# A change to a kernel

A Trainium2 kernel in raw Bass. Each change is traced through the code before it is run; then its result is given, and at the end why.

## The inputs

From the reference program:

~~~python
kernel_name = 'mk_metaformer_d2_conv_nchw256_r4_a414dd'
~~~

The reference program's inputs, by name, type and shape:

~~~text
x: float32 [8, 64, 16, 16]
L0_conv_w_off: float32 [27, 64, 3, 3]
L0_conv_b_off: float32 [27]
L0_conv_w: float32 [64, 64, 3, 3]
L0_conv_b: float32 [64]
L0_conv_gamma: float32 [64]
L0_conv_beta: float32 [64]
L0_conv_run_mean: float32 [64]
L0_conv_run_var: float32 [64]
L0_ffn_U_i: float32 [64, 64]
L0_ffn_V_i: float32 [64, 64]
L0_ffn_b_i: float32 [64]
L0_ffn_U_f: float32 [64, 64]
L0_ffn_V_f: float32 [64, 64]
L0_ffn_b_f: float32 [64]
L0_ffn_U_c: float32 [64, 64]
L0_ffn_V_c: float32 [64, 64]
L0_ffn_b_c: float32 [64]
L0_ffn_U_o: float32 [64, 64]
L0_ffn_V_o: float32 [64, 64]
L0_ffn_b_o: float32 [64]
L1_conv_offset_w: float32 [27, 64, 3, 3]
L1_conv_offset_b: float32 [27]
L1_conv_dcn_w: float32 [64, 64, 3, 3]
L1_ffn_router_w: float32 [8, 64]
L1_ffn_w1: float32 [8, 682, 64]
L1_ffn_w2: float32 [8, 64, 682]
L1_ffn_w3: float32 [8, 682, 64]
~~~

## The kernel

This version passes the check below. Parts that the changes do not touch are left out, as marked.

~~~python
from contextlib import ExitStack
import concourse.bass as bass
from concourse import mybir
F32 = mybir.dt.float32
F16 = mybir.dt.float16
I32 = mybir.dt.int32
ALU = mybir.AluOpType
ACT = mybir.ActivationFunctionType
AX = mybir.AxisListType
B, C, H, W = 8, 64, 16, 16
T = H * W
BQ = B // 2
COLS = BQ * T
P = 2 * C
TAPS = 9
OFF = 3 * TAPS
PW = W + 2
PADN = PW * PW
NP = 6
KG = 3
MATS = 2 * TAPS * 2
TG = 4
NG = MATS // TG
LAG = 4
NEXT = LAG - 1
TL = 5
RING = 3
SR = 6
SSCALE = 1024.0
ZTOP = 8
STEPS = H * W
CHUNK = 256
E = 8
HID = 682
FT = HID // 128
REST = HID % 128
PAIRS = E // 2
PT = 2 * FT + 1
PH = PT * 128
# ... lines 40 to 42 left out
PAIRK = 2 * PH // CHUNK + W2B * C // CHUNK
MAX0 = 4
POWER = MAX0 + W13K + W2K
SPLIT = (POWER + 16, POWER + 30 + 2 * PAIRK)
MLAG = 3
MR = 4
KTOP = 14
XSCALE = 256.0
ZSCALE = 2.0 ** (ZTOP - KTOP) / XSCALE
WTOP = 14
HSCALE = 2.0 ** 15 / (2 * C) ** 2
NCH = 4
CH = B * T // NCH
JJ = CH // 128
def build(nc, x, consts, conv_w, conv_b, sample_w, bn, lstm_u, lstm_v, lstm_b, router, w13, w2, out):
    with ExitStack() as ctx:
        def sb(name, shape, dt=F32):
            return ctx.enter_context(nc.sbuf_tensor(name, shape, dt))
        def sem(name):
            return ctx.enter_context(nc.semaphore(name))
        bank = [ctx.enter_context(nc.psum_tensor(f"bank{i}", [P, 512], F32)) for i in range(8)]
        tent_c = sb("tent_c", [P, 2, 2, TAPS, 16])
        ident = sb("ident", [P, P])
# ... lines 66 to 91 left out
        cmax = sb("cmax", [P, 2])
        cpow = sb("cpow", [1, 3, 2])
        csc = sb("csc", [P, 2, 2])
        ores = sb("ores", [P, T])
        lu = sb("lu", [P, 2, 192])
        lv = sb("lv", [C, 192])
        lb = sb("lb", [1, 192])
        ones = sb("ones", [1, 128])
        hr = sb("hr", [C, 2 * W, B])
        scan_io = sb("scan_io", [C, 2 * B * 3 + 8])
        cell = bank[7][0:C, 0:B * 3].rearrange("p (b k) -> p b k", k=3)
        scan_add = scan_io[:, 0:24]
        scan_mul = scan_io[:, 26:50]
        scan_one = scan_io[:, 0:52].rearrange("p (a n) -> p a n", a=2)[:, :, 0:24] \
            .rearrange("p a (b k) -> p a b k", k=3)[:, :, :, 1]
        scan_ig = scan_io[:, 0:56].rearrange("p (a n) -> p a n", a=2)[:, :, 0:24] \
            .rearrange("p a (b k) -> p a b k", k=3)[:, :, :, 0]
        scan_hc = scan_add.rearrange("p (b k) -> p b k", k=3)[:, :, 2]
        tcell = sb("tcell", [C, B])
        tog = sb("tog", [C, B])
        hup = sb("hup", [P, 2, BQ, W])
        rw = sb("rw", [P, 2 * E])
        wmax = sb("wmax", [P, 2])
        wpart = sb("wpart", [P, W13K + W2K])
        wpow = sb("wpow", [1, 3, 2])
        wsc = sb("wsc", [P, 8])
        w13s = sb("w13s", [P, PAIRS, 2 * PH])
        wh = [sb(f"wh{q}", [P, 2 * PH], F16) for q in range(2)]
# ... lines 120 to 123 left out
        def over(t, at, shape, dt=F32):
            n = 1
            for size in shape[1:]:
                n *= size
            flat = t.rearrange("p a b c -> p (a b c)")
            if dt == F16:
                return flat[:, at:at + n // 2].bitcast(F16)
            return flat[:, at:at + n]
        epsc = sb("epsc", [P, 3])
        dev = sb("dev", [P, 16])
# ... lines 134 to 140 left out
            .rearrange("p (u n) -> p u n", u=MR)
        hl = zw[1][:, :, :, :, :].rearrange("p a b c d -> p (a b c d)")[:, 0:MR * 512] \
            .rearrange("p (u n) -> p u n", u=MR)
        gt = xc[:, :].rearrange("p (k g e) -> p k g e", k=8, e=E)
        small = spare[:, 0:128].rearrange("p (k g) -> p k g", k=8)
        g1 = spare[:, 128:256].rearrange("p (j h e) -> p j h e", j=8, h=2)
        ge = spare[:, 256:320].rearrange("p (q j h k) -> p q j h k", q=2, j=8, h=2)
        def place(p, g):
            return (NG * p + g) % SR
        S = {}
        def s(name):
            if name not in S:
                S[name] = sem(name)
            return S[name]
        for l in range(2):
            for n in ("pads", "flat", "taps", "conv_done", "om_sb", "omt_ps", "omt_sb", "z_ps", "z_act",
                      "z_dve", "sig", "tent", "st_ready", "tr_done", "s_high", "s_low", "sz_done",
                      "dist", "far", "tents", "osb", "out_ps", "out_sb", "res"):
                s(f"c{l}_{n}")
        for l in range(4):
            for n in ("mean", "xc", "sq", "var", "sd", "rs", "rb", "rt", "xn"):
                s(f"n{l}_{n}")
        for n in ("ld_const", "ld_mean", "ld_x", "ld_conv", "ld_lstm", "ld_w13", "ld_late", "ld_w2",
                  "zero", "bn_a", "bn_d",
                  "c_max", "c_tr", "c_pow", "c_bc", "c_scale",
                  "w_part", "w_max", "w_tr", "w_pow", "w_bc", "w_scale", "w_fac", "w_high", "w_split", "w_stored", "l_scaled",
                  "l_gi", "l_o", "l_act", "l_oact", "l_c", "l_tc", "l_h", "l_hc", "l_up", "l_res", "l_init",
                  "m_w0", "m_w1", "m_high", "m_scaled", "m_parts", "m_log", "m_max", "m_exp", "m_sm", "m_ge",
                  "m_h", "m_silu", "m_hid", "m_hh", "m_hl", "m_zero", "m_y", "m_acc", "m_sum", "m_tr",
                  "m_out", "st_out"):
            s(n)
        def pixels(t, p0, p1, b4):
            return t[p0:p1, bass.ts(b4, T)]
        block = ctx.enter_context(nc.Block())
        @block.sync
        def _(sp):
# ... lines 177 to 188 left out
            sp.dma_start(lu[:, :, :], lstm_u).then_inc(s("ld_lstm"), 16)
            sp.dma_start(lv[:, :], lstm_v).then_inc(s("ld_lstm"), 16)
            sp.dma_start(lb[:, :], lstm_b).then_inc(s("ld_lstm"), 16)
            sp.dma_start(rw[:, :], router).then_inc(s("ld_late"), 16)
# ... lines 193 to 197 left out
            def parts(q):
                kept = w13s[:, 2 + q, :].bitcast(F16).rearrange("p (k n) -> p k n", k=2)
                kept2 = w2f[:, 2 + q, :, :].rearrange("p a c -> p (a c)").bitcast(F16)
                used2 = w2p[q][:, :, :, :].rearrange("p a k c -> p (a k c)")
                return ((kept[:, 0, :], wh[q][:, :]), (kept[:, 1, :], wl[q][:, :]), (kept2, used2))
            for q in range(2):
                sp.wait_ge(s("w_split"), q + 1)
                for kept, used in parts(q):
                    sp.dma_start(kept, used).then_inc(s("w_stored"), 16)
            for q in range(2):
                sp.wait_ge(s("w_stored"), 96)
                sp.wait_ge(s("m_h"), 2 * NCH * PT * (q + 1))
                sp.wait_ge(s("m_y"), NCH * (q + 1))
                for kept, used in parts(q):
                    sp.dma_start(used, kept).then_inc(s(f"m_w{q}"), 16)
            for q in range(2):
                sp.wait_ge(s("m_out"), q + 1)
# ... lines 215 to 220 left out
        def _(pe):
            def norm(l, ready, middle=None, end=None):
                for wait_sem, v in ready:
                    pe.wait_ge(s(wait_sem), v)
                for j in range(2):
                    nc.tensor.matmul(bank[j][:, :], mean_w[:, :], xs[:, j * 512:j * 512 + 512],
                                     start=True, stop=True).then_inc(s(f"n{l}_mean"), 1)
                for j in range(8):
                    if j % 4 == 0:
                        pe.wait_ge(s(f"n{l}_sq"), j // 4 + 1)
                    mm = nc.tensor.matmul(bank[2][:, 2 * j:2 * j + 2], sq[:, j * 128:j * 128 + 128],
                                          mean_w[:, 0:P:C], start=(j == 0), stop=True, skip_group_check=True)
                mm.then_inc(s(f"n{l}_var"), 1)
                if middle:
                    middle()
                pe.wait_ge(s(f"n{l}_rb"), 1)
                for j in range(8):
                    mm = nc.tensor.transpose(bank[j // 4][:, j % 4 * 128:j % 4 * 128 + 128],
                                             sq[:, j * 128:j * 128 + 128], ident[:, :])
                    if j % 4 == 3:
                        mm.then_inc(s(f"n{l}_rt"), 1)
                if end:
                    end()
# ... lines 244 to 258 left out
                def turn_offsets(m):
                    pe.wait_ge(s(c + "om_sb"), m + 1)
                    for t in range(2):
                        mm = nc.tensor.transpose(bank[0][:, 256 + t * OFF:256 + (t + 1) * OFF],
                                                 om[:, t * 128:t * 128 + 128], ident[0:OFF, 0:OFF])
                    mm.then_inc(s(c + "omt_ps"), 1)
                def taps(m, half):
                    p = m % 2
                    pe.wait_ge(s(c + "flat"), 2 * m + 2)
                    if m + half > 0:
                        pe.wait_ge(s(c + "z_dve"), 4 * m + 2 * half)
                    src = flat[p][:, half * 128:half * 128 + 128]
                    for j, k0, k1 in ((0, 0, TL), (1, TL, TAPS)):
                        for part in range(2):
                            mm = nc.tensor.matmul(bank[1 + j][:, 0:(k1 - k0) * C], src,
                                                  samp[l][:, part, k0 * C:k1 * C],
                                                  start=(part == 0), stop=(part == 1))
                        mm.then_inc(s(c + "z_ps"), 1)
                def turn_weights(m, g):
                    last = TG * g + TG - 1
                    pe.wait_ge(s(c + "st_ready"), 6 * m + last // (2 * KG) + 1)
                    if NG * m + g >= RING:
                        pe.wait_ge(s(c + "s_low"), NG * m + g - RING + 1)
                    for k in range(TG):
                        t, tap, half = (TG * g + k) // 18, (TG * g + k) % 18 // 2, k % 2
                        mm = nc.tensor.transpose(bank[3 + g % RING][:, k * 128:k * 128 + 128],
                                                 st[m % 2][:, t, tap, half * 128:half * 128 + 128], ident[:, :])
                    mm.then_inc(s(c + "tr_done"), 1)
# ... lines 287 to 303 left out
                def turn(i):
                    pe.wait_ge(s(c + "osb"), i + 1)
                    if i > 0:
                        pe.wait_ge(s(c + "out_sb"), i)
                    for t in range(2):
                        for k in range(2):
                            mm = nc.tensor.matmul(bank[7][:, t * 128:t * 128 + 128],
                                                  osb[:, t, k, :, :].rearrange("p h c -> p (h c)"), ident[:, :],
                                                  start=(t == 0 and k == 0), stop=(k == 1), skip_group_check=True)
                    mm.then_inc(s(c + "out_ps"), 1)
# ... lines 314 to 344 left out
            def turn_max():
                pe.wait_ge(s("c_max"), 2)
                for k in range(2):
                    nc.tensor.transpose(bank[3][0:1, k * 128:k * 128 + 128], cmax[:, k:k + 1], ident[:, :])\
                        .then_inc(s("c_tr"), 1)
            def spread():
                pe.wait_ge(s("l_init"), 1)
                pe.wait_ge(s("c_pow"), 3)
                nc.tensor.matmul(bank[3][:, 256:258], ones[:, :], cpow[:, 2, :], start=True, stop=True)\
                    .then_inc(s("c_bc"), 1)
            norm(0, [("ld_x", 32)], turn_max, spread)
            pe.wait_ge(s("ld_conv"), 16 * 5)
            pe.wait_ge(s("n0_xn"), 2)
            conv(0)
            def gates_x(r, k):
                q = r % 2
                gate, part = k // 3, k % 3
                lo = (C, 0, 2 * C)[gate]
                bk, col = (bank[5 + q], 0) if gate == 2 else (bank[3 + q], gate * 128)
                if part == 0:
                    nc.tensor.matmul(bk[0:C, col:col + 128], lb[:, lo:lo + C], ones[:, :],
                                     start=(gate != 1), stop=False, skip_group_check=True)
                else:
                    hf = part - 1
                    rhs = xn[:, :].rearrange("p (b t) -> p b t", b=BQ)[:, :, r * W:r * W + W]
                    nc.tensor.matmul(bk[0:C, col + hf * C:col + hf * C + C], lu[:, hf, lo:lo + C], rhs,
                                     start=False, stop=False, skip_group_check=True)
            def biases():
                pe.wait_ge(s("ld_lstm"), 16 * 3)
                pe.wait_ge(s("l_init"), 3)
                pe.wait_ge(s("l_scaled"), 4)
                for gate in range(3):
                    gates_x(0, 3 * gate)
            norm(1, [("c0_res", BQ)], biases)
            pe.wait_ge(s("n1_xn"), 2)
            def largest_weights():
                pe.wait_ge(s("w_max"), 2)
                for k in range(2):
                    nc.tensor.transpose(bank[0][0:1, k * 128:k * 128 + 128], wmax[:, k:k + 1], ident[:, :])\
                        .then_inc(s("w_tr"), 1)
            def spread_scales():
                pe.wait_ge(s("w_pow"), 3)
                nc.tensor.matmul(bank[1][:, 0:2], ones[:, :], wpow[:, 2, :], start=True, stop=True)\
                    .then_inc(s("w_bc"), 1)
            for k in range(9):
                if k % 3 > 0:
                    gates_x(0, k)
            for n in range(STEPS):
                r, t = n // W, n % W
                pe.wait_ge(s("l_h"), n + 1)
                prev = hr[:, (n - 1) % (2 * W), :]
                both = bank[3 + r % 2][0:C, 0:256].rearrange("p (k b t) -> p k t b", k=2, t=W)
                go = bank[5 + r % 2][0:C, 0:128].rearrange("p (b t) -> p t b", t=W)[:, t, :]
                nc.tensor.matmul(both[:, 0, t, :], lv[:, C:2 * C], prev, start=False, stop=True,
                                 skip_group_check=True)
                nc.tensor.matmul(both[:, 1, t, :], lv[:, 0:C], prev, start=False, stop=True,
                                 skip_group_check=True).then_inc(s("l_gi"), 1)
                nc.tensor.matmul(go, lv[:, 2 * C:3 * C], prev, start=False, stop=True,
                                 skip_group_check=True).then_inc(s("l_o"), 1)
                if n == POWER + 2:
                    largest_weights()
                elif n == POWER + 7:
                    spread_scales()
                if 3 <= t < 12 and r + 1 < H:
                    gates_x(r + 1, t - 3)
            pe.wait_ge(s("ld_late"), 32)
            norm(2, [("l_res", H)])
            pe.wait_ge(s("n2_xn"), 2)
            conv(1)
            norm(3, [("c1_res", BQ)])
            for j in range(8):
                if j % 4 == 0:
                    pe.wait_ge(s("n3_xn"), j // 4 + 1)
                mm = nc.tensor.matmul(bank[6][:, j * 16:j * 16 + 16], xn[:, j * 128:j * 128 + 128], rw[:, :],
                                      start=(j == 0), stop=True, skip_group_check=True)
            mm.then_inc(s("m_log"), 1)
            pe.wait_ge(s("m_parts"), 2)
            U = 2 * NCH * PT
            with pe.Fori(0, PAIRS // 2) as i:
                def first(u):
                    q, ch, k0 = u // (NCH * PT), u // PT % NCH, u % PT * 128
                    tok = slice(ch * CH, ch * CH + CH)
                    if u % (NCH * PT) == 0:
                        pe.wait_ge(s(f"m_w{q}"), 48 * i + 48)
                    pe.wait_ge(s("m_hid"), U * i + u + 1)
                    for k in range(2):
                        col = k * PH + k0
                        bk = bank[2 * k + u % 2]
                        nc.tensor.matmul(bk[:, :], wh[q][:, col:col + 128], xp[:, tok], start=True, stop=False)
                        nc.tensor.matmul(bk[:, :], wl[q][:, col:col + 128], xp[:, tok], start=False, stop=True)\
                            .then_inc(s("m_h"), 1)
                def second(u):
# ... lines 437 to 464 left out
        def _(act):
            act.dma_start(mean_w[:, :], consts[:, 0:P]).then_inc(s("ld_mean"), 16)
            act.dma_start(ident[:, :], consts[:, P:2 * P]).then_inc(s("ld_mean"), 16)
            def norm(l, eps, following):
                nc.scalar.preload_act_table(ACT.Sqrt)
                for j in range(2):
                    col = slice(j * 512, j * 512 + 512)
                    act.wait_ge(s(f"n{l}_xc"), j + 1)
                    nc.scalar.activation(sq[:, col], xc[:, col], ACT.Square).then_inc(s(f"n{l}_sq"), 1)
                act.wait_ge(s(f"n{l}_var"), 1)
                nc.scalar.activation(dev[:, :], bank[2][:, 0:16], ACT.Sqrt, bias=epsc[:, eps:eps + 1])\
                    .then_inc(s(f"n{l}_sd"), 1)
                nc.scalar.preload_act_table(following)
            def conv(l):
                c = f"c{l}_"
                def pads(m):
                    p, b4 = m % 2, m // 2
                    own, other = C * p, C * (1 - p)
                    if m > 1:
                        act.wait_ge(s(c + "conv_done"), m - 1)
                    src = pixels(xn, own, own + C, b4).rearrange("c (y x) -> c y x", x=W)
                    for lo, x0 in ((own, 1), (other, 0)):
                        dst = pad[p][lo:lo + C, :].rearrange("c (y x) -> c y x", x=PW)
                        nc.scalar.copy(dst[:, 1:1 + H, x0:x0 + W], src).then_inc(s(c + "pads"), 1)
                def offsets(m):
                    act.wait_ge(s(c + "conv_done"), m + 1)
                    nc.scalar.activation(om[:, :], bank[0][0:OFF, 0:T], ACT.Identity,
                                         bias=convb[:, l:l + 1]).then_inc(s(c + "om_sb"), 1)
                def turned(m):
                    p = m % 2
                    if m > 1:
                        act.wait_ge(s(c + "tent"), m - 1)
                    act.wait_ge(s(c + "omt_ps"), m + 1)
                    nc.scalar.copy(omt[p][:, :, :].rearrange("p t k -> p (t k)"), bank[0][:, 256:256 + 2 * OFF])\
                        .then_inc(s(c + "omt_sb"), 1)
                    act.wait_ge(s(c + "omt_sb"), m + 1)
                    nc.scalar.activation(sig[p][:, :, :], omt[p][:, :, 2 * TAPS:OFF], ACT.Sigmoid)\
                        .then_inc(s(c + "sig"), 1)
                def tents(m):
                    act.wait_ge(s(c + "dist"), m + 1)
                    nc.scalar.activation(far[:, :, :, :], dist[:, :, :, :], ACT.Abs).then_inc(s(c + "far"), 1)
                    act.wait_ge(s(c + "far"), m + 1)
                    if m > 1:
                        act.wait_ge(s(c + "st_ready"), 6 * (m - 1))
                    nc.scalar.activation(tent[m % 2][:, :, :, :], far[:, :, :, :], ACT.Relu, scale=-1.0,
                                         bias=epsc[:, 2:3]).then_inc(s(c + "tents"), 1)
                def taps(m, half):
                    for j, k0, k1 in ((0, 0, TL), (1, TL, TAPS)):
                        act.wait_ge(s(c + "z_ps"), 4 * m + 2 * half + j + 1)
                        nc.scalar.activation(zw[m % 2][:, half, k0:k1, 0, :],
                                             bank[1 + j][:, 0:(k1 - k0) * C].rearrange("p (k c) -> p k c", c=C),
                                             ACT.Copy, scale=ZSCALE).then_inc(s(c + "z_act"), 1)
                def high(m, g):
                    act.wait_ge(s(c + "tr_done"), NG * m + g + 1)
                    if NG * m + g >= SR:
                        act.wait_ge(s(c + "sz_done"), NG * m + g - SR + 1)
                    nc.scalar.activation(shi[:, place(m % 2, g), :, :].rearrange("p k n -> p (k n)"),
                                         bank[3 + g % RING][:, :], ACT.Copy, scale=SSCALE)\
                        .then_inc(s(c + "s_high"), 1)
                def summed(i):
                    act.wait_ge(s(c + "sz_done"), NG * (2 * i + 2))
                    if i > 0:
                        act.wait_ge(s(c + "out_ps"), i)
                    for p in range(2):
                        ins = nc.scalar.copy(osb[:, :, :, p, :],
                                             bank[6][:, p * 256:p * 256 + 256]
                                             .rearrange("p (t k c) -> p t k c", t=2, k=2))
                    ins.then_inc(s(c + "osb"), 1)
                def result(i):
                    act.wait_ge(s(c + "out_ps"), i + 1)
                    if i > 0:
                        act.wait_ge(s(c + "res"), i)
                    if l == 0:
                        nc.scalar.activation(ores[:, :], bank[7][:, 0:T], ACT.Relu, scale=bnw[:, 0:1],
                                             bias=bnw[:, 4:5]).then_inc(s(c + "out_sb"), 1)
                    else:
                        nc.scalar.activation(ores[:, :], bank[7][:, 0:T], ACT.Copy, scale=csc[:, 1, 1:2])\
                            .then_inc(s(c + "out_sb"), 1)
# ... lines 543 to 584 left out
            conv(0)
            norm(1, 1, ACT.Tanh)
            def high_part(k):
                e, c = (2, 3, 0, 1)[k // PAIRK], k % PAIRK
                q = e % 2
                if k == 0:
                    act.wait_ge(s("w_scale"), 2)
                if k == 2 * PAIRK:
                    act.wait_ge(s("w_stored"), 96)
                if c < 2 * PH // CHUNK:
                    col = slice(c * CHUNK, c * CHUNK + CHUNK)
                    nc.scalar.activation(wh[q][:, col], w13s[:, e, col], ACT.Copy, scale=wsc[:, 0:1])\
                        .then_inc(s("w_high"), 1)
                else:
                    a = (c - 2 * PH // CHUNK) * (CHUNK // C)
                    row = slice(a, a + CHUNK // C)
                    nc.scalar.activation(w2p[q][:, row, 0, :], w2f[:, e, row, :], ACT.Copy, scale=wsc[:, 1:2])\
                        .then_inc(s("w_high"), 1)
            def lift(r, hf):
                if r >= 2:
                    act.wait_ge(s("l_res"), r - 1)
                nc.scalar.activation(hup[C * hf:C * hf + C, r % 2, :, :],
                                     hr[:, r % 2 * W:r % 2 * W + W, BQ * hf:BQ * hf + BQ].rearrange("p t b -> p b t"),
                                     ACT.Copy, scale=0.5).then_inc(s("l_up"), 1)
            act.wait_ge(s("l_init"), 3)
            for n in range(STEPS):
                r, t = n // W, n % W
                both = bank[3 + r % 2][0:C, 0:256].rearrange("p (k b t) -> p k t b", k=2, t=W)[:, :, t, :]
                go = bank[5 + r % 2][0:C, 0:128].rearrange("p (b t) -> p t b", t=W)[:, t, :]
                act.wait_ge(s("l_gi"), n + 1)
                nc.scalar.activation(scan_ig, both, ACT.Tanh).then_inc(s("l_act"), 1)
                act.wait_ge(s("l_o"), n + 1)
                nc.scalar.activation(tog[:, :], go, ACT.Tanh).then_inc(s("l_oact"), 1)
                act.wait_ge(s("l_c"), n + 1)
                nc.scalar.activation(tcell[:, :], cell[:, :, 2], ACT.Tanh, scale=0.5).then_inc(s("l_tc"), 1)
                if r > 0 and 1 <= t <= 2:
                    lift(r - 1, t - 1)
                for part in range(2):
                    if SPLIT[part] <= n < SPLIT[part] + 2 * PAIRK:
                        high_part(2 * PAIRK * part + n - SPLIT[part])
            act.wait_ge(s("l_h"), STEPS + 1)
            for hf in range(2):
                lift(H - 1, hf)
# ... lines 628 to 639 left out
            U = 2 * NCH * PT
            with act.Fori(0, PAIRS // 2) as i:
                def high(u):
                    act.wait_ge(s("m_hid"), U * i + u + 3)
                    nc.scalar.copy(hh[:, u % MR, :], hid[:, u % MR, :]).then_inc(s("m_hh"), 1)
# ... lines 645 to 652 left out
        def _(gp):
# ... lines 654 to 658 left out
            def conv(l):
                c = f"c{l}_"
                def outer(m):
                    p = m % 2
                    gp.wait_ge(s(c + "tents"), m + 1)
                    gp.wait_ge(s(c + "tent"), m + 1)
                    if m > 1:
                        gp.wait_ge(s(c + "tr_done"), NG * (m - 1))
                    for t in range(2):
                        for k in range(0, TAPS, KG):
                            ty = tent[p][:, t, k:k + KG, :].unsqueeze(3).broadcast_to([P, KG, 16, 16])
                            tx = tentx[p][:, t, k:k + KG, :].unsqueeze(2).broadcast_to([P, KG, 16, 16])
                            nc.gpsimd.tensor_tensor(
                                st[p][:, t, k:k + KG, :].rearrange("p k (y x) -> p k y x", x=16), ty, tx, ALU.mult)\
                                .then_inc(s(c + "st_ready"), 1)
                def add(i):
                    gp.wait_ge(s(c + "out_sb"), i + 1)
                    nc.gpsimd.tensor_tensor(pixels(xs, 0, P, i), pixels(xs, 0, P, i), ores[:, :], ALU.add)\
                        .then_inc(s(c + "res"), 1)
                for m in range(B):
                    outer(m)
                    if m % 2 == 1 and m > 1:
                        add((m - 3) // 2)
                add(BQ - 1)
# ... lines 683 to 701 left out
            U = 2 * NCH * PT
# ... lines 703 to 708 left out
        def _(dve):
            def norm(l, first=None, second=None):
                for j in range(2):
                    col = slice(j * 512, j * 512 + 512)
                    dve.wait_ge(s(f"n{l}_mean"), j + 1)
                    nc.vector.tensor_tensor(xc[:, col], xs[:, col], bank[j][:, :], ALU.subtract)\
                        .then_inc(s(f"n{l}_xc"), 1)
                if first:
                    first()
                dve.wait_ge(s(f"n{l}_sd"), 1)
                nc.vector.reciprocal(dev[:, :], dev[:, :]).then_inc(s(f"n{l}_rs"), 1)
                dve.wait_ge(s(f"n{l}_rs"), 1)
                nc.vector.tensor_copy(sq[:, :].rearrange("p (k c) -> p k c", c=C),
                                      dev[:, :].unsqueeze(2).broadcast_to([P, 16, C])).then_inc(s(f"n{l}_rb"), 1)
                if second:
                    second()
                for j in range(2):
                    col = slice(j * 512, j * 512 + 512)
                    dve.wait_ge(s(f"n{l}_rt"), j + 1)
                    nc.vector.tensor_tensor(xn[:, col], xc[:, col], bank[j][:, :], ALU.mult)\
                        .then_inc(s(f"n{l}_xn"), 1)
            def conv(l):
                c = f"c{l}_"
                def flats(m):
                    p, b4 = m % 2, m // 2
                    own, other = C * p, C * (1 - p)
                    if m > 1:
                        dve.wait_ge(s(c + "z_ps"), 4 * (m - 1))
                    whole = pixels(xn, own, own + C, b4)
                    nc.vector.tensor_scalar(flat[p][own:own + C, :], whole, XSCALE, None, ALU.mult)\
                        .then_inc(s(c + "flat"), 1)
                    dve.wait_ge(s(c + "flat"), 2 * m + 1)
                    nc.vector.scalar_tensor_tensor(out=flat[p][other:other + C, :], in0=whole, scalar=XSCALE,
                                                   in1=flat[p][own:own + C, :], op0=ALU.mult, op1=ALU.subtract)\
                        .then_inc(s(c + "flat"), 1)
                def tap_images(m, half):
                    for j, k0, k1 in ((0, 0, TL), (1, TL, TAPS)):
                        dve.wait_ge(s(c + "z_act"), 4 * m + 2 * half + j + 1)
                        nc.vector.scalar_tensor_tensor(
                            out=zw[m % 2][:, half, k0:k1, 1, :],
                            in0=bank[1 + j][:, 0:(k1 - k0) * C].rearrange("p (k c) -> p k c", c=C),
                            scalar=ZSCALE, in1=zw[m % 2][:, half, k0:k1, 0, :],
                            op0=ALU.mult, op1=ALU.subtract).then_inc(s(c + "z_dve"), 1)
                def distances(m):
                    dve.wait_ge(s(c + "omt_sb"), m + 1)
                    if m > 0:
                        dve.wait_ge(s(c + "far"), m)
                    shift = omt[m % 2][:, :, 0:2 * TAPS].unsqueeze(3).broadcast_to([P, 2, 2 * TAPS, 16])
                    nc.vector.tensor_tensor(dist[:, :, :, :], tent_c[:, :, :, :, :].rearrange("p t a k n -> p t (a k) n"),
                                            shift, ALU.add).then_inc(s(c + "dist"), 1)
                def weighted(m):
                    p = m % 2
                    dve.wait_ge(s(c + "tents"), m + 1)
                    dve.wait_ge(s(c + "sig"), m + 1)
                    nc.vector.tensor_tensor(tentx[p][:, :, :, :], tent[p][:, :, TAPS:2 * TAPS, :],
                                            sig[p][:, :, :].unsqueeze(3).broadcast_to([P, 2, TAPS, 16]), ALU.mult)\
                        .then_inc(s(c + "tent"), 1)
                def low(m, g):
                    dve.wait_ge(s(c + "s_high"), NG * m + g + 1)
                    nc.vector.scalar_tensor_tensor(out=slo[:, place(m % 2, g), :, :].rearrange("p k n -> p (k n)"),
                                                   in0=bank[3 + g % RING][:, :], scalar=SSCALE,
                                                   in1=shi[:, place(m % 2, g), :, :].rearrange("p k n -> p (k n)"),
                                                   op0=ALU.mult, op1=ALU.subtract).then_inc(s(c + "s_low"), 1)
# ... lines 772 to 794 left out
            def largest():
                dve.wait_ge(s("ld_conv"), 80)
                dve.wait_ge(s("ld_late"), 32)
                for l in range(2):
                    nc.vector.tensor_reduce(cmax[:, l:l + 1], samw[l][:, :], AX.X,
                                            ALU.max, apply_absolute_value=True).then_inc(s("c_max"), 1)
            def power(name, pw, src, top):
                dve.wait_ge(s(f"{name}_tr"), 2)
                nc.vector.reduce_max(pw[:, 0, :], src[0:1, 0:256].rearrange("p (k n) -> p k n", k=2), AX.X)\
                    .then_inc(s(f"{name}_pow"), 1)
                dve.wait_ge(s(f"{name}_pow"), 1)
                nc.vector.tensor_scalar(pw[:, 1, :], pw[:, 0, :], 2.0 ** -100, 2.0 ** -top, ALU.max, ALU.mult)\
                    .then_inc(s(f"{name}_pow"), 1)
                dve.wait_ge(s(f"{name}_pow"), 2)
                nc.vector.tensor_scalar(pw[:, 2, :].bitcast(I32), pw[:, 1, :].bitcast(I32), 0x7F800000, None,
                                        ALU.bitwise_and).then_inc(s(f"{name}_pow"), 1)
            nc.vector.memset(ones[:, :], 1.0).then_inc(s("l_init"), 1)
            nc.vector.memset(scan_io[:, :], 0.0).then_inc(s("l_init"), 1)
            dve.wait_ge(s("l_init"), 2)
            nc.vector.memset(scan_one, 1.0).then_inc(s("l_init"), 1)
            nc.vector.memset(hr[:, 2 * W - 1, :], 0.0).then_inc(s("l_h"), 1)
            norm(0, largest, lambda: power("c", cpow, bank[3], KTOP))
            dve.wait_ge(s("c_bc"), 1)
            nc.vector.reciprocal(csc[:, :, 0], bank[3][:, 256:258]).then_inc(s("c_scale"), 1)
            nc.vector.tensor_scalar(csc[:, :, 1], bank[3][:, 256:258], 2.0 ** (KTOP - ZTOP) / SSCALE, None,
                                    ALU.mult).then_inc(s("c_scale"), 1)
            def split_taps(l):
                dve.wait_ge(s("c_scale"), 2)
                nc.vector.tensor_scalar(samp[l][:, 0, :], samw[l][:, :], csc[:, l, 0:1], None, ALU.mult)\
                    .then_inc(s(f"c{l}_taps"), 1)
                dve.wait_ge(s(f"c{l}_taps"), 1)
                nc.vector.scalar_tensor_tensor(out=samp[l][:, 1, :], in0=samw[l][:, :], scalar=csc[:, l, 0:1],
                                               in1=samp[l][:, 0, :], op0=ALU.mult, op1=ALU.subtract)\
                    .then_inc(s(f"c{l}_taps"), 1)
            dve.wait_ge(s("bn_a"), 1)
            nc.vector.reciprocal(bnw[:, 1:2], bnw[:, 0:1]).then_inc(s("bn_d"), 1)
            dve.wait_ge(s("bn_d"), 1)
            nc.vector.tensor_tensor(bnw[:, 2:3], bnw[:, 1:2], bnp[:, 0:1], ALU.mult).then_inc(s("bn_d"), 1)
            nc.vector.tensor_tensor(bnw[:, 3:4], bnp[:, 4:5], bnp[:, 2:3], ALU.subtract).then_inc(s("bn_d"), 1)
            dve.wait_ge(s("bn_d"), 3)
            nc.vector.tensor_tensor(bnw[:, 5:6], bnw[:, 3:4], bnw[:, 2:3], ALU.mult).then_inc(s("bn_d"), 1)
            dve.wait_ge(s("bn_d"), 4)
            nc.vector.tensor_tensor(bnw[:, 4:5], bnw[:, 5:6], bnp[:, 1:2], ALU.add).then_inc(s("bn_d"), 1)
            dve.wait_ge(s("c_scale"), 2)
            nc.vector.tensor_tensor(bnw[:, 0:1], bnw[:, 2:3], csc[:, 0, 1:2], ALU.mult).then_inc(s("bn_d"), 1)
            dve.wait_ge(s("ld_const"), 32)
            conv(0)
            norm(1)
            def largest_part(k):
                if k == 0:
                    dve.wait_ge(s("ld_w13"), 16 * 2 * PAIRS)
                    dve.wait_ge(s("ld_w2"), 16 * PAIRS)
                if k < W13K:
                    part = w13s[:, :, :].rearrange("p e n -> p (e n)")[:, k * CHUNK:k * CHUNK + CHUNK]
                else:
                    part = w2f[:, :, :, :].rearrange("p e a c -> p (e a c)")
                    part = part[:, (k - W13K) * CHUNK:(k - W13K) * CHUNK + CHUNK]
                nc.vector.tensor_reduce(wpart[:, k:k + 1], part, AX.X, ALU.max, apply_absolute_value=True)\
                    .then_inc(s("w_part"), 1)
            def scales(k):
                if k < 2:
                    dve.wait_ge(s("w_part"), W13K + W2K)
                    part = wpart[:, 0:W13K] if k == 0 else wpart[:, W13K:W13K + W2K]
                    nc.vector.reduce_max(wmax[:, k:k + 1], part, AX.X).then_inc(s("w_max"), 1)
                elif k == 4:
                    power("w", wpow, bank[0], WTOP)
                elif k == 9:
                    dve.wait_ge(s("w_bc"), 1)
                    nc.vector.tensor_copy(wsc[:, 2:4], bank[1][:, 0:2]).then_inc(s("w_scale"), 1)
                elif k == 10:
                    nc.vector.reciprocal(wsc[:, 0:2], bank[1][:, 0:2]).then_inc(s("w_scale"), 1)
                elif k == 11:
                    dve.wait_ge(s("w_scale"), 2)
                    nc.vector.tensor_scalar(wsc[:, 4:5], wsc[:, 2:3], 1 / XSCALE, None, ALU.mult)\
                        .then_inc(s("w_fac"), 1)
                elif k == 12:
                    nc.vector.tensor_scalar(wsc[:, 5:6], wsc[:, 0:1], HSCALE / XSCALE / 4.0 ** WTOP, None, ALU.mult)\
                        .then_inc(s("w_fac"), 1)
                elif k == 13:
                    nc.vector.scalar_tensor_tensor(out=wsc[:, 6:7], in0=wsc[:, 2:3], scalar=4.0 ** WTOP / HSCALE,
                                                   in1=wsc[:, 2:3], op0=ALU.mult, op1=ALU.mult)\
                        .then_inc(s("w_fac"), 1)
                elif k == 14:
                    dve.wait_ge(s("w_fac"), 3)
                    nc.vector.tensor_tensor(wsc[:, 7:8], wsc[:, 6:7], wsc[:, 3:4], ALU.mult).then_inc(s("w_fac"), 1)
            def low_part(k):
                e, c = (2, 3, 0, 1)[k // PAIRK], k % PAIRK
                q = e % 2
                dve.wait_ge(s("w_high"), k + 1)
                if c < 2 * PH // CHUNK:
                    col = slice(c * CHUNK, c * CHUNK + CHUNK)
                    nc.vector.scalar_tensor_tensor(out=wl[q][:, col], in0=w13s[:, e, col], scalar=wsc[:, 0:1],
                                                   in1=wh[q][:, col], op0=ALU.mult, op1=ALU.subtract)
                else:
                    a = (c - 2 * PH // CHUNK) * (CHUNK // C)
                    row = slice(a, a + CHUNK // C)
                    ins = nc.vector.scalar_tensor_tensor(out=w2p[q][:, row, 1, :], in0=w2f[:, e, row, :],
                                                         scalar=wsc[:, 1:2], in1=w2p[q][:, row, 0, :],
                                                         op0=ALU.mult, op1=ALU.subtract)
                    if c == PAIRK - 1 and k < 2 * PAIRK:
# ... lines 895 to 898 left out
            def residual(r):
                dve.wait_ge(s("l_up"), 2 * (r + 1))
                row = slice(r * W, r * W + W)
                nc.vector.tensor_tensor(xsv[:, :, row], xsv[:, :, row], hup[:, r % 2, :, :], ALU.add)\
                    .then_inc(s("l_res"), 1)
            dve.wait_ge(s("l_init"), 3)
            for n in range(STEPS):
                r, t = n // W, n % W
                if n > 0:
                    dve.wait_ge(s("l_hc"), n)
                dve.wait_ge(s("l_act"), n + 1)
                nc.vector.tensor_tensor_scan(cell[:, :, :].rearrange("p b k -> p (b k)"),
                                             scan_mul, scan_add, 0.0, ALU.mult, ALU.add).then_inc(s("l_c"), 1)
                dve.wait_ge(s("l_oact"), n + 1)
                dve.wait_ge(s("l_tc"), n + 1)
                nc.vector.scalar_tensor_tensor(out=hr[:, n % (2 * W), :], in0=tog[:, :], scalar=1.0, in1=tcell[:, :],
                                               op0=ALU.add, op1=ALU.mult).then_inc(s("l_h"), 1)
                if n < STEPS - 1:
                    dve.wait_ge(s("l_h"), n + 2)
                    nc.vector.scalar_tensor_tensor(out=scan_hc, in0=hr[:, n % (2 * W), :], scalar=0.5,
                                                   in1=cell[:, :, 2], op0=ALU.mult, op1=ALU.mult)\
                        .then_inc(s("l_hc"), 1)
                if r > 0 and t == 4:
                    residual(r - 1)
                if MAX0 <= n < POWER:
                    largest_part(n - MAX0)
                elif POWER <= n < POWER + 15:
                    scales(n - POWER)
                for part in range(2):
# ... lines 928 to 935 left out
            def col(k):
                return gt[:, k, :, :]
            def wide(a):
                return a.unsqueeze(2).broadcast_to([P, 16, E])
            red = [small[:, k, :] for k in range(8)]
            sm = [0]
            def note(ins):
                sm[0] += 1
                ins.then_inc(s("m_sm"), 1)
                dve.wait_ge(s("m_sm"), sm[0])
# ... lines 946 to 977 left out
            U = 2 * NCH * PT
# ... lines 979 to 1009 left out
            for q in range(2):
                half = slice(8 * q, 8 * q + 8)
                nc.vector.tensor_tensor(sq[:, q * 512:q * 512 + 512].rearrange("p (g c) -> p g c", c=C),
                                        parts[:, half, 0, :], parts[:, half, 1, :], ALU.add).then_inc(s("m_sum"), 1)
            for q in range(2):
                dve.wait_ge(s("m_tr"), q + 1)
                nc.vector.tensor_tensor(xs[:, q * 512:q * 512 + 512], xs[:, q * 512:q * 512 + 512],
                                        bank[6 + q][:, :], ALU.add).then_inc(s("m_out"), 1)
def kernel(**inputs):
    import numpy as np
# ... lines 1020 to 1031 left out
    rank = np.tile(E - np.arange(E), (P, 1))
    consts = np.concatenate([mean, np.eye(P), rank, tents], 1).astype(f)
    def halves(t, fill):
        return np.stack([np.concatenate([t, fill], 0), np.concatenate([fill, t], 0)], 1)
    def conv_weights(w, order):
        w = w[order]
        main = np.stack([w[:, :, ky, kx] for ky in range(3) for kx in (0, 2)], 0)
        zero = np.zeros_like(w[:, :, 0, 0])
        side = np.stack([t for ky in range(3) for t in (w[:, :, ky, 1], zero)], 0)
        return halves(main.transpose(2, 0, 1), side.transpose(2, 0, 1))
    def sample_weights(w):
        t = w.transpose(1, 2, 3, 0).reshape(C, TAPS * C)
        return np.concatenate([t, t], 0)
# ... lines 1045 to 1051 left out
    gates = ("c", "i", "o")
# ... lines 1053 to 1077 left out
    dram = {k: nc.dram_tensor(k, v.shape, F32, kind="ExternalInput").ap() for k, v in arrays.items()}
    out = nc.dram_tensor("out", (B, C, H, W), F32, kind="ExternalOutput").ap()
# ... lines 1080 to 1084 left out
~~~

## The check

Each version is built for the chip and then run in the instruction-level simulator with its race detector on. The run must end, and the outputs must be finite and agree with the reference within bounds. A version can fail by a data race, a semaphore race, a deadlock, NaN or inf, wrong values, a read of memory that it has not written, or a refusal by the build. The simulator fills memory that was never written with NaN and refuses most reads of bytes that still belong to an earlier tile.

## Change 1, to the kernel above

~~~diff
--- before.py
+++ after.py
@@ -98,16 +98,12 @@
         lb = sb("lb", [1, 192])
         ones = sb("ones", [1, 128])
         hr = sb("hr", [C, 2 * W, B])
-        scan_io = sb("scan_io", [C, 2 * B * 3 + 8])
+        scan_add = sb("scan_add", [C, B, 3])
         cell = bank[7][0:C, 0:B * 3].rearrange("p (b k) -> p b k", k=3)
-        scan_add = scan_io[:, 0:24]
-        scan_mul = scan_io[:, 26:50]
-        scan_one = scan_io[:, 0:52].rearrange("p (a n) -> p a n", a=2)[:, :, 0:24] \
-            .rearrange("p a (b k) -> p a b k", k=3)[:, :, :, 1]
-        scan_ig = scan_io[:, 0:56].rearrange("p (a n) -> p a n", a=2)[:, :, 0:24] \
-            .rearrange("p a (b k) -> p a b k", k=3)[:, :, :, 0]
-        scan_hc = scan_add.rearrange("p (b k) -> p b k", k=3)[:, :, 2]
-        tcell = sb("tcell", [C, B])
+        gates = bank[0][0:C, 0:B * 3]
+        gate_in = gates.rearrange("p (b k) -> p k b", k=3)
+        kept = scan_add[:, :, 2]
+        tcell = bank[7][0:C, 64:64 + B]
         tog = sb("tog", [C, B])
         hup = sb("hup", [P, 2, BQ, W])
         rw = sb("rw", [P, 2 * E])
@@ -147,6 +143,10 @@
         ge = spare[:, 256:320].rearrange("p (q j h k) -> p q j h k", q=2, j=8, h=2)
         def place(p, g):
             return (NG * p + g) % SR
+        def gate_banks(r, t):
+            q = r % 2
+            return [bk[0:C, lo:lo + 128].rearrange("p (b t) -> p t b", t=W)[:, t, :]
+                    for bk, lo in ((bank[3 + q], 0), (bank[5 - 4 * q], 0), (bank[6], q * 128))]
         S = {}
         def s(name):
             if name not in S:
@@ -164,7 +164,7 @@
                   "zero", "bn_a", "bn_d",
                   "c_max", "c_tr", "c_pow", "c_bc", "c_scale",
                   "w_part", "w_max", "w_tr", "w_pow", "w_bc", "w_scale", "w_fac", "w_high", "w_split", "w_stored", "l_scaled",
-                  "l_gi", "l_o", "l_act", "l_oact", "l_c", "l_tc", "l_h", "l_hc", "l_up", "l_res", "l_init",
+                  "l_i", "l_gi", "l_o", "l_iact", "l_act", "l_oact", "l_c", "l_tc", "l_h", "l_hc", "l_up", "l_res", "l_init", "l_zero",
                   "m_w0", "m_w1", "m_high", "m_scaled", "m_parts", "m_log", "m_max", "m_exp", "m_sm", "m_ge",
                   "m_h", "m_silu", "m_hid", "m_hh", "m_hl", "m_zero", "m_y", "m_acc", "m_sum", "m_tr",
                   "m_out", "st_out"):
@@ -360,10 +360,10 @@
                 q = r % 2
                 gate, part = k // 3, k % 3
                 lo = (C, 0, 2 * C)[gate]
-                bk, col = (bank[5 + q], 0) if gate == 2 else (bank[3 + q], gate * 128)
+                bk, col = ((bank[3 + q], 0), (bank[5 - 4 * q], 0), (bank[6], q * 128))[gate]
                 if part == 0:
                     nc.tensor.matmul(bk[0:C, col:col + 128], lb[:, lo:lo + C], ones[:, :],
-                                     start=(gate != 1), stop=False, skip_group_check=True)
+                                     start=True, stop=False, skip_group_check=True)
                 else:
                     hf = part - 1
                     rhs = xn[:, :].rearrange("p (b t) -> p b t", b=BQ)[:, :, r * W:r * W + W]
@@ -380,11 +380,11 @@
             def largest_weights():
                 pe.wait_ge(s("w_max"), 2)
                 for k in range(2):
-                    nc.tensor.transpose(bank[0][0:1, k * 128:k * 128 + 128], wmax[:, k:k + 1], ident[:, :])\
+                    nc.tensor.transpose(bank[2][0:1, k * 128:k * 128 + 128], wmax[:, k:k + 1], ident[:, :])\
                         .then_inc(s("w_tr"), 1)
             def spread_scales():
                 pe.wait_ge(s("w_pow"), 3)
-                nc.tensor.matmul(bank[1][:, 0:2], ones[:, :], wpow[:, 2, :], start=True, stop=True)\
+                nc.tensor.matmul(bank[2][:, 256:258], ones[:, :], wpow[:, 2, :], start=True, stop=True)\
                     .then_inc(s("w_bc"), 1)
             for k in range(9):
                 if k % 3 > 0:
@@ -393,11 +393,10 @@
                 r, t = n // W, n % W
                 pe.wait_ge(s("l_h"), n + 1)
                 prev = hr[:, (n - 1) % (2 * W), :]
-                both = bank[3 + r % 2][0:C, 0:256].rearrange("p (k b t) -> p k t b", k=2, t=W)
-                go = bank[5 + r % 2][0:C, 0:128].rearrange("p (b t) -> p t b", t=W)[:, t, :]
-                nc.tensor.matmul(both[:, 0, t, :], lv[:, C:2 * C], prev, start=False, stop=True,
-                                 skip_group_check=True)
-                nc.tensor.matmul(both[:, 1, t, :], lv[:, 0:C], prev, start=False, stop=True,
+                gi, gg, go = gate_banks(r, t)
+                nc.tensor.matmul(gi, lv[:, C:2 * C], prev, start=False, stop=True,
+                                 skip_group_check=True).then_inc(s("l_i"), 1)
+                nc.tensor.matmul(gg, lv[:, 0:C], prev, start=False, stop=True,
                                  skip_group_check=True).then_inc(s("l_gi"), 1)
                 nc.tensor.matmul(go, lv[:, 2 * C:3 * C], prev, start=False, stop=True,
                                  skip_group_check=True).then_inc(s("l_o"), 1)
@@ -406,6 +405,8 @@
                 elif n == POWER + 7:
                     spread_scales()
                 if 3 <= t < 12 and r + 1 < H:
+                    if t >= 9:
+                        pe.wait_ge(s("l_oact"), n + 1)
                     gates_x(r + 1, t - 3)
             pe.wait_ge(s("ld_late"), 32)
             norm(2, [("l_res", H)])
@@ -606,13 +607,14 @@
                 nc.scalar.activation(hup[C * hf:C * hf + C, r % 2, :, :],
                                      hr[:, r % 2 * W:r % 2 * W + W, BQ * hf:BQ * hf + BQ].rearrange("p t b -> p b t"),
                                      ACT.Copy, scale=0.5).then_inc(s("l_up"), 1)
-            act.wait_ge(s("l_init"), 3)
+            act.wait_ge(s("l_zero"), 1)
             for n in range(STEPS):
                 r, t = n // W, n % W
-                both = bank[3 + r % 2][0:C, 0:256].rearrange("p (k b t) -> p k t b", k=2, t=W)[:, :, t, :]
-                go = bank[5 + r % 2][0:C, 0:128].rearrange("p (b t) -> p t b", t=W)[:, t, :]
+                gi, gg, go = gate_banks(r, t)
+                act.wait_ge(s("l_i"), n + 1)
+                nc.scalar.activation(gate_in[:, 1, :], gi, ACT.Tanh).then_inc(s("l_iact"), 1)
                 act.wait_ge(s("l_gi"), n + 1)
-                nc.scalar.activation(scan_ig, both, ACT.Tanh).then_inc(s("l_act"), 1)
+                nc.scalar.activation(gate_in[:, 2, :], gg, ACT.Tanh).then_inc(s("l_act"), 1)
                 act.wait_ge(s("l_o"), n + 1)
                 nc.scalar.activation(tog[:, :], go, ACT.Tanh).then_inc(s("l_oact"), 1)
                 act.wait_ge(s("l_c"), n + 1)
@@ -809,9 +811,9 @@
                 nc.vector.tensor_scalar(pw[:, 2, :].bitcast(I32), pw[:, 1, :].bitcast(I32), 0x7F800000, None,
                                         ALU.bitwise_and).then_inc(s(f"{name}_pow"), 1)
             nc.vector.memset(ones[:, :], 1.0).then_inc(s("l_init"), 1)
-            nc.vector.memset(scan_io[:, :], 0.0).then_inc(s("l_init"), 1)
+            nc.vector.memset(scan_add[:, :, :], 1.0).then_inc(s("l_init"), 1)
             dve.wait_ge(s("l_init"), 2)
-            nc.vector.memset(scan_one, 1.0).then_inc(s("l_init"), 1)
+            nc.vector.memset(kept, 0.0).then_inc(s("l_init"), 1)
             nc.vector.memset(hr[:, 2 * W - 1, :], 0.0).then_inc(s("l_h"), 1)
             norm(0, largest, lambda: power("c", cpow, bank[3], KTOP))
             dve.wait_ge(s("c_bc"), 1)
@@ -840,6 +842,7 @@
             dve.wait_ge(s("ld_const"), 32)
             conv(0)
             norm(1)
+            nc.vector.memset(gates, 0.0).then_inc(s("l_zero"), 1)
             def largest_part(k):
                 if k == 0:
                     dve.wait_ge(s("ld_w13"), 16 * 2 * PAIRS)
@@ -857,12 +860,12 @@
                     part = wpart[:, 0:W13K] if k == 0 else wpart[:, W13K:W13K + W2K]
                     nc.vector.reduce_max(wmax[:, k:k + 1], part, AX.X).then_inc(s("w_max"), 1)
                 elif k == 4:
-                    power("w", wpow, bank[0], WTOP)
+                    power("w", wpow, bank[2], WTOP)
                 elif k == 9:
                     dve.wait_ge(s("w_bc"), 1)
-                    nc.vector.tensor_copy(wsc[:, 2:4], bank[1][:, 0:2]).then_inc(s("w_scale"), 1)
+                    nc.vector.tensor_copy(wsc[:, 2:4], bank[2][:, 256:258]).then_inc(s("w_scale"), 1)
                 elif k == 10:
-                    nc.vector.reciprocal(wsc[:, 0:2], bank[1][:, 0:2]).then_inc(s("w_scale"), 1)
+                    nc.vector.reciprocal(wsc[:, 0:2], bank[2][:, 256:258]).then_inc(s("w_scale"), 1)
                 elif k == 11:
                     dve.wait_ge(s("w_scale"), 2)
                     nc.vector.tensor_scalar(wsc[:, 4:5], wsc[:, 2:3], 1 / XSCALE, None, ALU.mult)\
@@ -906,16 +909,17 @@
                 r, t = n // W, n % W
                 if n > 0:
                     dve.wait_ge(s("l_hc"), n)
+                dve.wait_ge(s("l_iact"), n + 1)
                 dve.wait_ge(s("l_act"), n + 1)
                 nc.vector.tensor_tensor_scan(cell[:, :, :].rearrange("p b k -> p (b k)"),
-                                             scan_mul, scan_add, 0.0, ALU.mult, ALU.add).then_inc(s("l_c"), 1)
+                                             gates, scan_add[:, :, :].rearrange("p b k -> p (b k)"), 0.0, ALU.mult, ALU.add).then_inc(s("l_c"), 1)
                 dve.wait_ge(s("l_oact"), n + 1)
                 dve.wait_ge(s("l_tc"), n + 1)
                 nc.vector.scalar_tensor_tensor(out=hr[:, n % (2 * W), :], in0=tog[:, :], scalar=1.0, in1=tcell[:, :],
                                                op0=ALU.add, op1=ALU.mult).then_inc(s("l_h"), 1)
                 if n < STEPS - 1:
                     dve.wait_ge(s("l_h"), n + 2)
-                    nc.vector.scalar_tensor_tensor(out=scan_hc, in0=hr[:, n % (2 * W), :], scalar=0.5,
+                    nc.vector.scalar_tensor_tensor(out=kept, in0=hr[:, n % (2 * W), :], scalar=0.5,
                                                    in1=cell[:, :, 2], op0=ALU.mult, op1=ALU.mult)\
                         .then_inc(s("l_hc"), 1)
                 if r > 0 and t == 4:
~~~

### Trace

1. Hunks in order.
- `scan_io` (`[C, 56]` SBUF) goes; `scan_add` is now `[C, 8, 3]`. `gates` and `gate_in` name bank 0, columns 0:24. `kept` is `scan_add[:, :, 2]`. `tcell` moves to bank 7, columns 64:72.
- `gate_banks(r, t)`: i in bank 3+q, g in bank 5-4q (5 or 1), o in bank 6 at column q*128.
- New semaphores `l_i`, `l_iact`, `l_zero`.
- `gates_x`: new placement, and `start=True` for every part 0.
- `largest_weights` and `spread_scales` move to bank 2 (0:256 and 256:258).
- PE step: three matmuls, with `l_i` after the first; at t >= 9 a wait on `l_oact` precedes `gates_x`.
- ACT: waits `l_zero`; two Tanh writes into bank 0 instead of one into SBUF.
- DVE: memsets of `scan_add`, `kept` and `gates`; `power` and `wsc` read bank 2; the scan takes `gates` and waits `l_iact`; `kept` replaces `scan_hc`.

2. Scan arithmetic. Before, `scan_ig` put i at add k=0 (columns 0+3b) and g at column 28+3b, which is mul k=2, because mul starts at 26. `scan_one` set k=1 of both to 1. The state ran i, then i+1, then g(i+1)+hc. Now k=0 has mul 0 and add 1, giving 1; k=1 has mul i and add 1, giving 1+i; k=2 has mul g and add `kept`, giving g(1+i)+kept. `gate_in` is "p k b", so index 1 receives i and index 2 receives g. The values are equal.

3. Initial values. The memset of `scan_add` to 1.0 is the second `l_init` increment, `dve.wait_ge(s("l_init"), 2)` follows, and `kept` becomes 0.0 as the third. k=0 and k=1 stay 1.0 for the whole loop. `gates` is zeroed after `norm(1)`; ACT waits `l_zero` 1 before its first write, and the scan waits `l_iact`, so the zeros at k=0 have landed before they are read. ACT's dropped wait on `l_init` 3 guarded `scan_io`, which ACT no longer writes.

4. Operand legality. The scan has `gates` in PSUM and `scan_add` in SBUF, so one PSUM tensor input. The hr instruction has `tog` in SBUF and `tcell` in PSUM. The `kept` instruction has hr in SBUF and `cell` in PSUM. All PSUM writes are fp32. These stay within the one-PSUM-input limit.

5. Bank 0: could the scan collide with ACT? ACT's write for n=1 waits `l_i` 2; PE issues that after `l_h` 2, and DVE produces `l_h` 2 after scan 0, whose completion `l_c` 1 let ACT make `l_tc`. Against norm(1): DVE's last read of bank 0 precedes its own memset, and PE's transposes into it were waited for through `n1_rt`. That ordering holds.

6. Bank 7: `cell` and `tcell` share it. ACT reads and writes it only between `l_c` n+1 and `l_tc` n+1, and DVE waits `l_tc` before reading `tcell`. DVE's later read of `cell` for `kept` meets no ACT access, since ACT next touches bank 7 after `l_c` n+2, and the next scan follows on DVE behind `l_hc`. No collision arises.

7. Bank 2: the transposes follow `w_max` 2, the reduction follows `w_tr` 2, the scale matmul follows `w_pow` 3 and the reads follow `w_bc`. The matmul's `start=True` clears bits only; the transposed data was read already, and nothing accumulates there. Closed by `pe.wait_ge(s("w_pow"), 3)`.

8. Bank 1, row 1 (q=1): the first write is at r=0, t=6 (k=3). PE waited `n1_xn` 2, so DVE has finished with bank 1. Banks 3, 4, 5 and 1 each hold one gate of one row parity, so `start=True` there clears only a row already consumed.

9. Bank 6: both row parities of the o gate share it, columns 0:128 for even rows and 128:256 for odd. Is there an engine collision? At t = 9, 10, 11 PE waits `l_oact` n+1, so ACT's read of `go` at step n is done, and its next read needs `l_o` n+2, later on PE. ACT does not need `gates_x` to produce that count, so the wait cannot deadlock: `l_o` n+1 was issued earlier in the same trip.

10. Bank 6 bits: what does `start=True` clear? The Trainium skill's PSUM page states that a `first_mm` matmul clears the written bits of the whole 2 KiB bank on the quadrants it writes, and that a later matmul without it overwrites where the bit is clear. The code rests on this too: norm starts bank 2 with `start=(j == 0)` only, although each j writes other columns, and the earlier `gates_x` had `start=(gate != 1)` for two gates in one bank.

11. Run row 0. In norm(1), `biases` writes bank 6 columns 0:128 with start=True; k=7 and k=8 accumulate the `lu` parts. Bits of 0:128 are set. Steps n=0 to 9 add the recurrent term with `start=False`, correctly. At t=9, after `go` of step 9, `gates_x(1, 6)` runs: part 0, gate 2, bank 6 columns 128:256, `start=True`, partitions 0:64. Both quadrants lose their bits over all 512 columns, including 0:128. k=7 and k=8 set bits only in 128:256.

12. Step n=10: `nc.tensor.matmul(go, lv[:, 2 * C:3 * C], prev, start=False, ...)` addresses column b*16+10 of 0:128. The bit is clear, so the product replaces bias plus input projection rather than adding. The same happens at t=11 to 15. `tog` is then the tanh of the recurrent term alone.

13. Does anything restore the bits? No matmul writes 0:128 of bank 6 between t=9 and t=15 of row 0 apart from the `go` matmuls themselves, each at its own t columns. Row 1: start of gate 2 for row 2 at t=9 (columns 0:128) clears 128:256 before t=10 to 15. A middle row such as 7 repeats this; row 15 escapes through `r + 1 < H`. So 15 rows lose the o gate's input part at 6 of 16 steps.

14. The consequence is finite: tanh stays bounded and no NaN arises. hr is wrong there, feeds the next steps through `prev` and `kept`, and enters `xs` through `residual`, then conv(1) and the expert stage. `skip_group_check=True` on these matmuls removes the group check that could object.

15. Weighing: gather, low_part and parts of conv are partly left out and are not needed for the finding. The races examined close by named waits, and no deadlock or illegal operand was found. The written-bit loss in bank 6 is certain on every schedule, since PE order fixes it. The forecast is wrong values, first at step n=10 of row 0.

Verdict before the run: it gives wrong values (chance of passing: 4 in 100).

### Result

The version failed with a data race.

~~~text
RaceCondition: Single-core race (core 0)
WRITE(bank0) without proper synchronization with prior op READ(bank0) which is DVE instruction #166, but this WRITE is only synchronized with DVE instructions through #165.
Prior Instruction I-10131 : DVE TensorTensor wait:S[n1_rt]>=1 out=[dt.float32@xn_set:[[1024, 128], [1, 512]]] in=[dt.float32@xc_set:[[1024, 128], [1, 512]], dt.float32@bank0_set:[[512, 128], [1, 512]]] op=AluOpType.mult  update:S[n1_xn]++1
Current Instruction I-10134 : DVE Memset out=[dt.float32@bank0_set:[[512, 64], [1, 24]]] mode=Const constant=0  update:S[l_zero]++1
~~~

## Trying a fix

The message pairs DVE #166, the `norm(1)` multiply that reads `bank[0]` and increments `n1_xn`, with the added Memset of `gates`, synchronized with DVE only through #165. `norm(1)` ends without a DVE wait on `n1_xn`, and `nc.vector.memset(gates, 0.0)` follows at once. Queue order does not prove that the read has completed. Waiting for `n1_xn` 2 before the memset covers both multiplies.

The second fault is in steps 10 to 13: `start=True` for the next row's o gate clears bits the current row still needs. Dropping the start would add onto the row two earlier. The three o parts must therefore follow the `go` matmul of t = 15, behind `l_oact`; they still precede the next row's first `go`.

~~~diff
--- before.py
+++ after.py
@@ -405,8 +405,10 @@
                 elif n == POWER + 7:
                     spread_scales()
-                if 3 <= t < 12 and r + 1 < H:
-                    if t >= 9:
-                        pe.wait_ge(s("l_oact"), n + 1)
+                if 3 <= t < 9 and r + 1 < H:
                     gates_x(r + 1, t - 3)
+                if t == W - 1 and r + 1 < H:
+                    pe.wait_ge(s("l_oact"), n + 1)
+                    for k in range(6, 9):
+                        gates_x(r + 1, k)
             pe.wait_ge(s("ld_late"), 32)
             norm(2, [("l_res", H)])
@@ -843,4 +845,5 @@
             conv(0)
             norm(1)
+            dve.wait_ge(s("n1_xn"), 2)
             nc.vector.memset(gates, 0.0).then_inc(s("l_zero"), 1)
             def largest_part(k):
~~~

The wait orders the memset after both reads, and both increments are already issued, so it cannot block. At t = 15 the clear meets no remaining `go` of that row, and ACT has read the last one. The `l_oact` count comes from matmuls PE has already issued, so no cycle arises. No memory or semaphore is added. The remaining risk is a further race on the moved banks that the first error hid, perhaps involving left-out lines; it weighs little. Chance of passing: 85 in 100.

The patched version passed the check.

The pass confirms the patched version as a whole in the simulator; it was not run on a chip. The wait on `n1_xn` supplies the missing order; 1 would do, since the second multiply reads bank 1. Moving the o parts cures the bit loss by the code, but no run tested that hunk alone or showed the wrong values. It gives up spreading these three parts over t = 9 to 11.

## Why change 1 failed

The recorded failure turns on one rule: an engine's write needs a wait or an explicit drain that covers an earlier read of the same bytes, on one engine too. Before the change no DVE write to bank 0 followed `norm(1)` directly; PE's next write there came behind `pe.wait_ge(s("n1_xn"), 2)`.

A second fault, which the run did not reach, breaks the PSUM rule of step 10: no `start=True` may fall in a bank while another group in the same quadrants still has to accumulate onto what it wrote. Before the change each row parity had its own bank for the o gate, `bank[5 + q]`.

On a chip, harm from the race is unlikely. The Trainium skill's VectorE page measures stale same-engine read-after-write, and found that one intervening DVE op removes it; here the j=1 multiply intervenes. This case is a write after a read, so carrying the result over is an inference, not run.

The trace in hindsight. Step 5 went wrong. It took "DVE's last read of bank 0 precedes its own memset" as enough for "That ordering holds". That was issue order taken for completion. The wait on `n1_rt`, rightly cited for PE's transposes, orders PE's write before DVE's read and does not show that the read is done. Listing the waits between the multiply with `.then_inc(s(f"n{l}_xn"), 1)` and the memset would have shown none on `n1_xn`. The code itself waits on DVE's own semaphores elsewhere, as in `dve.wait_ge(s(f"n{l}_rs"), 1)`.

Steps 10 to 13, the written bits of bank 6, agree with the Trainium skill's PSUM page, and the count of 15 rows with 6 steps each holds. No run shows it, because the checker stopped at the race during the earlier memset, and the patched version starts the next row's o gate only after the current row's last `go`. Step 15 therefore erred in "The races examined close by named waits" and ranked a later fault first.

To carry over. When an instruction is added that overwrites a buffer in PSUM or SBUF, look for a wait covering every earlier reader of those bytes, including readers on the same engine; a wait that guarded the reader's own input does not cover its completion. When groups share a bank and a quadrant, check also that no `start=True` of one falls between the first write and the last accumulation of the other.
